# A change to a kernel

A Trainium2 kernel in Tile for eight cores. Each change is traced through the code before it is run; then its result is given, and at the end why.

## The kernel

This version passes the check below.

~~~python
import contextlib
import numpy as np
import ml_dtypes
import concourse.bass as bass
from concourse import mybir
from concourse.libnrt import PhysicalAddress, get_dma_mask_from_physical, logical_to_physical_core_id
AF = mybir.ActivationFunctionType
OP = mybir.AluOpType
BF = mybir.dt.bfloat16
F32 = mybir.dt.float32
F16 = mybir.dt.float16
U32 = mybir.dt.uint32
I32 = mybir.dt.int32
E = mybir.EngineType
def _route(arm, rank):
    dst = logical_to_physical_core_id(arm.logical - arm.logical % 8 + rank, arm.node_id_4, trn_type="TRN2")
    return PhysicalAddress.from_phys(dst), get_dma_mask_from_physical(arm.pa.phys, dst)
def _arrivals(arm):
    phys = [logical_to_physical_core_id(arm.logical - arm.logical % 8 + r, arm.node_id_4, trn_type="TRN2") for r in range(8)]
    return sum(bin(get_dma_mask_from_physical(p, phys[0])).count("1") for p in phys[1:])
def input_shard_spec():
    return {"L0_attn_x": (("core_a", "core_b", "hbm"), None, None)}
def _consts():
    P = 128
    r = np.arange(P)
    ident = np.eye(P, dtype=np.float32)
    swap = np.where(r < 64, r, 64 + (r - 64 + 32) % 64)
    perm = np.zeros((P, P), np.float32)
    perm[swap, r] = 1.0
    ff = (r[:, None] % 64 == r[None, :] % 64).astype(np.float32)
    flip = np.zeros((P, P), np.float32)
    flip[r, (r // 64) * 64 + 63 - r % 64] = 1.0
    ones = np.ones((P, P), np.float32)
    ut = (r[:, None] < r[None, :]).astype(np.float32)
    half = 32
    pos = np.arange(512, dtype=np.float32)
    inv = (np.float32(10000.0) ** (-np.arange(half, dtype=np.float32) / np.float32(half))).astype(np.float32)
    sinu = pos[:, None] * inv[None, :]
    sin, cos = np.sin(sinu).T, np.cos(sinu).T
    cs = np.concatenate([cos, cos, -sin, sin], 0)
    one0 = np.zeros((P, P), np.float32)
    one0[0] = 1.0
    cen = np.eye(256, dtype=np.float32) - np.float32(1 / 256)
    cen = np.concatenate([cen[:P], cen[P:]], 1)
    a = np.concatenate([ident, perm, cen], 1).astype(ml_dtypes.bfloat16)
    b = np.concatenate([ff, flip, cs, ones, ut, one0], 1).astype(ml_dtypes.bfloat16)
    iota2 = np.broadcast_to(np.arange(1024)[None], (P, 1024))
    iotat = np.broadcast_to(np.arange(512)[None], (P, 512))
    aux = np.zeros((P, 4, 4))
    aux[:, :, 0] = r[:, None] + 128 * np.arange(4)[None]
    h = np.concatenate([iota2, iotat, aux.reshape(P, 16)], 1).astype(np.float16)
    iota8 = np.broadcast_to(np.arange(8)[None], (P, 8))
    slotid = r[:, None] + 128 * np.arange(8)[None]
    f = np.concatenate([iota8, slotid], 1).astype(np.float32)
    return a, b, h, f
def kernel(tc, ins, outs):
    nc = tc.nc
    out = outs[0]
    I = {k.replace("L0_attn_", "").replace("L0_ffn_", "f_"): v for k, v in ins.items()}
    cd = [nc.inline_tensor(v, name=f"k_consts{i}") for i, v in enumerate(_consts())]
    rdram = nc.dram_tensor("k_rel", [1, 128], BF)
    V, S, G, T = nc.vector, nc.scalar, nc.gpsimd, nc.tensor
    def row2(ap):
        return ap.rearrange("(r c) -> r c", c=128)
    with (
        tc.sbuf_pool(name="w", bufs=1) as wp,
        tc.sbuf_pool(name="sb", bufs=2) as sb,
        tc.psum_pool(name="ps", bufs=1) as ps,
        contextlib.ExitStack() as es,
    ):
        def W(shape, dt, name):
            return wp.tile(shape, dt, name=name)
        def mm(shape=(128, 512), dt=F32):
            return ps.tile(list(shape), dt, name="mm", tag="mm", bufs=4)
        def tp(shape=(128, 1024), dt=BF):
            return ps.tile(list(shape), dt, name="tp", tag="tp", bufs=2)
        def ac(shape=(128, 2, 256), dt=F32):
            return ps.tile(list(shape), dt, name="ac", tag="ac", bufs=2)
        es.enter_context(tc.manual_schedule())
        vecA = W([32, 128], BF, "vecA")
        V.memset(vecA[:], 0.0)
        wu = W([128, 512], BF, "wu")
        V.memset(wu[:], 0.0)
        neghalf = W([128, 4], F32, "neghalf")
        G.memset(neghalf[:], -0.5)
        brow = W([128, 1280], BF, "brow")
        G.memset(brow[:], 0.0)
        q, q2, q3 = nc.sync, nc.scalar, nc.gpsimd
        x = W([128, 4, 256], BF, "x")
        ca = W([128, 768], BF, "ca")
        pe = W([1, 65], BF, "pe")
        wqk = W([128, 256], BF, "wqk")
        wv = W([128, 4, 256], BF, "wv")
        wg = W([128, 4, 256], BF, "wg")
        wo = W([128, 2, 512], BF, "wo")
        w2 = W([128, 256], BF, "w2")
        cb = W([128, 1152], BF, "cb")
        xs = I["x"][0].rearrange("(c p) d -> p c d", p=128)
        q.dma_start(out=x[:, 0:2, :], in_=xs[:, 0:2, :])
        q2.dma_start(out=ca[:], in_=cd[0][:, :])
        q.dma_start(out=x[:, 2:4, :], in_=xs[:, 2:4, :])
        q2.dma_start(out=vecA[9:11], in_=row2(I["ln1_w"]))
        q2.dma_start(out=vecA[11:13], in_=row2(I["ln1_b"]))
        q3.dma_start(out=w2[:], in_=I["ln2_w"][None, :].to_broadcast([128, 256]))
        q3.dma_start(out=pe[:], in_=I["pos_emb"][None, :])
        q.dma_start(out=wqk[:], in_=bass.AP(tensor=I["Wqk"], offset=0, ap=[[0, 2], [256, 64], [1, 256]]))
        q2.dma_start(out=vecA[0:1, 0:64], in_=I["bqk"][None, :])
        q.dma_start(out=wo[:], in_=I["Wo"].rearrange("(c p) d -> p c d", p=128))
        q.dma_start(out=vecA[1:5, 0:64], in_=I["gamma"][:, :])
        q.dma_start(out=vecA[5:9, 0:64], in_=I["beta"][:, :])
        S.preload_act_table_set("silu_and_others")
        ident, perm, cen = ca[:, 0:128], ca[:, 128:256], ca[:, 256:768].rearrange("p (k d) -> p k d", k=2)
        q.dma_start(out=wv[:], in_=I["Wv"].rearrange("(c p) d -> p c d", p=128))
        q.dma_start(out=vecA[17:19], in_=row2(I["bo"]))
        q.dma_start(out=vecA[13:17], in_=row2(I["bg"]))
        q.dma_start(out=wg[:], in_=I["Wg"].rearrange("(c p) d -> p c d", p=128))
        q.dma_start(out=brow[0:1, 0:512], in_=I["bv"][None, :])
        q.dma_start(out=cb[:], in_=cd[1][:, :])
        ff, flip, cs = cb[:, 0:128], cb[:, 128:256], cb[:, 256:768]
        ones, ut, one0 = cb[:, 768:896], cb[:, 896:1024], cb[:, 1024:1152]
        b2 = W([128, 256], BF, "b2")
        rel = W([1, 128], BF, "rel")
        vecB = W([88, 128], BF, "vecB")
        late = [lambda: q.dma_start(out=b2[:], in_=I["ln2_b"][None, :].to_broadcast([128, 256]))]
        q.dma_start(out=vecB[64:72], in_=row2(I["f_bfc_s"]))
        q.dma_start(out=vecB[0:64], in_=I["f_bfc"].rearrange("e (r c) -> (e r) c", c=128))
        q.dma_start(out=vecB[72:88], in_=I["f_bproj"].rearrange("e (r c) -> (e r) c", c=128))
        q.dma_start(out=brow[0:1, 1024:1280], in_=I["f_bproj_s"][None, :])
        wr = W([128, 2, 8], BF, "wr")
        late[0]()
        q.dma_start(out=wr[:], in_=I["f_Wr"].rearrange("(c p) e -> p c e", p=128))
        ch = W([128, 1552], F16, "ch")
        cf = W([128, 16], F32, "cf")
        iota, iotat, aux = ch[:, 0:1024], ch[:, 1024:1536], ch[:, 1536:1552].rearrange("p (c a) -> p c a", c=4)
        iota8, slotid = cf[:, 0:8], cf[:, 8:16]
        every = [W([128, 8, 512], BF, f"every{h}") for h in range(2)]
        vg = W([128, 8, 512], BF, "vg")
        xga = W([128, 2, 1536], BF, "xga")
        yTa = W([128, 2, 1536], BF, "yTa")
        yte = [W([128, 2, 512], BF, f"yte{i}") for i in range(3)]
        def bn(c, src, st, mv):
            V.bn_stats(st[:, c, :], src)
            V.bn_aggr(mv[:, c, :], st[:, c, :])
        def rstd(mv, cs_):
            n = cs_.stop - cs_.start
            ve = sb.tile([128, n], F32, name="ve", bufs=4)
            V.tensor_scalar(ve[:], mv[:, cs_, 1], 1e-5, None, OP.add)
            rs = sb.tile([128, n], F32, name="rs", bufs=8)
            G.tensor_tensor(rs[:], ve[:], neghalf[:, 0:n], OP.pow)
            return rs
        def transp(dst, blocks, idn, eng):
            t = tp()
            for n, b in enumerate(blocks):
                T.transpose(t[:, 128 * n : 128 * n + 128], b, ident if idn is None else idn)
            eng(dst, t[:, : 128 * len(blocks)])
        def flat(t):
            return t[:].rearrange("p a b -> p (a b)")
        def warm(n, after=None):
            p = tp((128, 512), F32)
            if after is not None:
                T.matmul(p[0:2, 0:2], after, after, start=True, stop=True)
            for _ in range(n):
                T.matmul(p[:], wu[:, 0:128], wu[:], start=True, stop=True)
        warm(10)
        st = W([128, 4, 6], F32, "st1")
        mv = W([128, 4, 2], F32, "mv1")
        xn = W([128, 4, 256], BF, "xn")
        rss = []
        for h in range(2):
            for c in (2 * h, 2 * h + 1):
                bn(c, x[:, c, :], st, mv)
            rss.append(rstd(mv, slice(2 * h, 2 * h + 2)))
        G.tensor_copy(rel[:], pe[:, 32:33].to_broadcast([1, 128]))
        G.tensor_copy(rel[:, 63:96], pe[:, 0:33])
        G.tensor_copy(rel[:, 31:63], pe[:, 32:0:-1])
        hank = W([128, 64], BF, "hank")
        wfc, wpj = [], []
        srcs = [(I["f_Wfc_s"], I["f_Wproj_s"])] + [(I["f_Wfc"][e], I["f_Wproj"][e]) for e in range(8)]
        for e in range(9):
            a = W([128, 2, 1024], BF, f"wfc{e}")
            if e == 0:
                q.dma_start(out=rdram[0:1, 0:128], in_=rel[:, 0:128])
            q.dma_start(out=a[:], in_=srcs[e][0].rearrange("(c p) h -> p c h", p=128))
            if e == 0:
                q.dma_start(out=hank[:], in_=bass.AP(tensor=rdram, offset=0, ap=[[0, 2], [1, 64], [1, 64]]))
                q.dma_start(out=cf[:], in_=cd[3][:, :])
                q.dma_start(out=ch[:], in_=cd[2][:, :])
            b = W([128, 8, 256], BF, f"wpj{e}")
            q.dma_start(out=b[:], in_=srcs[e][1].rearrange("(c p) h -> p c h", p=128))
            wfc.append(a)
            wpj.append(b)
        im = W([128, 2, 256], BF, "im")
        woT = W([128, 4, 512], BF, "woT")
        wop = [None] * 4
        def wot(j, i):
            if i == 0:
                wop[j] = mm()
            for k in range(2):
                T.matmul(wop[j][:, 256 * i : 256 * i + 256], wo[:, k, 128 * j : 128 * j + 128], (im if i else cen)[:, k, :], start=k == 0, stop=k == 1)
        wqkT = W([128, 2, 128], BF, "wqkT")
        transp(flat(wqkT), [wqk[:, 128 * k : 128 * k + 128] for k in range(2)], perm, S.copy)
        xT = W([128, 2, 512], BF, "xT")
        xtp = [ac((128, 512), BF) for k in range(2)]
        def xnorm(c):
            V.tensor_scalar(xn[:, c, :], x[:, c, :], mv[:, c, 0:1], rss[c // 2][:, c % 2 : c % 2 + 1], OP.subtract, OP.mult)
            for k in range(2):
                T.transpose(xtp[k][:, 128 * c : 128 * c + 128], xn[:, c, 128 * k : 128 * k + 128], ident)
        xnorm(0)
        xnorm(1)
        wot(0, 0)
        wot(1, 0)
        V.tensor_tensor(im[:], cen, w2[:, None, :].to_broadcast([128, 2, 256]), OP.mult)
        xnorm(2)
        xnorm(3)
        V.tensor_copy(vecA[0:9, 64:96], vecA[0:9, 32:64])
        V.tensor_copy(vecA[0:9, 96:128], vecA[0:9, 0:32])
        cA = W([128, 32], F32, "cA")
        t = tp()
        T.transpose(t[:, 0:32], vecA[:], ident[0:32, 0:32])
        V.tensor_copy(cA[:], t[:, 0:32])
        V.tensor_scalar(xT[:, 0, :], xtp[0][:], cA[:, 9:10], cA[:, 11:12], OP.mult, OP.add)
        S.activation(xT[:, 1, :], xtp[1][:], AF.Identity, scale=cA[:, 10:11], bias=cA[:, 12:13])
        wvT = W([128, 2, 512], BF, "wvT")
        transp(flat(wvT), [wv[:, j, 128 * k : 128 * k + 128] for k in range(2) for j in range(4)], None, V.tensor_copy)
        wot(0, 1)
        S.copy(woT[:, 0, :], wop[0][:])
        u_ps = ac((128, 512))
        for k in range(2):
            T.matmul(u_ps[:], wqkT[:, k, :], xT[:, k, :], start=k == 0, stop=k == 1)
        u = W([128, 512], BF, "u")
        S.activation(u[:], u_ps[:], AF.Silu, bias=cA[:, 0:1])
        wgT = W([128, 2, 512], BF, "wgT")
        transp(flat(wgT), [wg[:, j, 128 * k : 128 * k + 128] for k in range(2) for j in range(4)], None, V.tensor_copy)
        bob = W([128, 2], BF, "bob")
        G.tensor_copy(bob[:], cA[:, 17:19])
        TT = {}
        def head(h):
            tt = W([128, 512], BF, f"T{h}")
            V.tensor_scalar(tt[:], u[:], cA[:, 1 + h : 2 + h], cA[:, 5 + h : 6 + h], OP.mult, OP.add)
            V.tensor_tensor(tt[:], tt[:], cs, OP.mult)
            TT[h] = tt
        v = vg[:, 0:4, :]
        gT = vg[:, 4:8, :]
        def val(c):
            p = mm()
            for k in range(2):
                T.matmul(p[:], xT[:, k, 128 * c : 128 * c + 128], wvT[:, k, :], start=k == 0, stop=False)
            T.matmul(p[:], one0, brow[:, 0:512], start=False, stop=True)
            S.activation(v[:, c, :], p[:], AF.Silu)
        def gate(j):
            p = mm()
            for k in range(2):
                T.matmul(p[:], wgT[:, k, 128 * j : 128 * j + 128], xT[:, k, :], start=k == 0, stop=k == 1)
            S.activation(gT[:, j, :], p[:], AF.Silu, bias=cA[:, 13 + j : 14 + j])
        wot(1, 1)
        val(0)
        S.copy(woT[:, 1, :], wop[1][:])
        head(2)
        val(1)
        head(0)
        kf = W([128, 512], BF, "kf")
        kfp = ac((128, 512))
        T.matmul(kfp[:], ff, TT[2][:], start=True, stop=True)
        S.copy(kf[:], kfp[:])
        val(2)
        head(3)
        for i in range(2):
            wot(2, i)
        V.tensor_copy(woT[:, 2, :], wop[2][:])
        val(3)
        bias = W([128, 128], F32, "bias")
        V.memset(bias[:], -1e30)
        bp = tp((128, 64), F32)
        T.matmul(bp[:], flip, hank[:], start=True, stop=True)
        V.tensor_copy(bias[0:64, 0:64], bp[0:64])
        V.tensor_copy(bias[64:128, 64:128], bp[64:128])
        p = mm()
        for c in range(4):
            s_ = slice(128 * c, 128 * c + 128)
            T.matmul(p[:, s_], kf[:, s_], TT[0][:, s_], start=True, stop=True)
        z = W([128, 4, 128], F32, "z")
        V.scalar_tensor_tensor(z[:], p[:].rearrange("p (a b) -> p a b", a=4), 1.0 / 64, bias[:, None, :].to_broadcast([128, 4, 128]), OP.mult, OP.add)
        at = W([128, 4, 128], BF, "at")
        V.scalar_tensor_tensor(at[:], z[:], 0.0, z[:], OP.max, OP.mult)
        lk = W([128, 4, 128], BF, "lk")
        p = mm()
        for c in range(4):
            s_ = slice(128 * c, 128 * c + 128)
            T.matmul(p[:, s_], TT[3][:, s_], ff, start=True, stop=True)
        S.copy(flat(lk), p[:])
        gate(0)
        for i in range(2):
            wot(3, i)
        V.tensor_copy(woT[:, 3, :], wop[3][:])
        kvp = mm()
        for c in range(4):
            T.matmul(kvp[:], lk[:, c, :], v[:, c, :], start=c == 0, stop=c == 3)
        kv = W([128, 512], BF, "kv")
        S.mul(kv[:], kvp[:], 1.0 / 512)
        head(1)
        gate(1)
        p = tp((128, 512), F32)
        for i, m in enumerate((cen, im)):
            for k in range(2):
                T.matmul(p[0:1, 256 * i : 256 * i + 256], bob[:, k : k + 1], m[:, k, :], start=k == 0, stop=k == 1)
        gate(2)
        gate(3)
        S.copy(brow[0:1, 512:1024], p[0:1, :])
        gd = W([128, 4, 512], BF, "gd")
        for j in range(4):
            p = mm()
            T.matmul(p[:], kv[:, 128 * j : 128 * j + 128], TT[1][:], start=True, stop=False)
            for c in range(4):
                T.matmul(p[:, 128 * c : 128 * c + 128], v[:, c, 128 * j : 128 * j + 128], at[:, c, :], start=False, stop=c == 3)
            V.tensor_tensor(gd[:, j, :], p[:], gT[:, j, :], OP.mult)
        cB = W([128, 88], F32, "cB")
        t = tp()
        T.transpose(t[:, 0:88], vecB[:], ident[0:88, 0:88])
        S.copy(cB[:], t[:, 0:88])
        S.preload_act_table_set("gelu_apprx_tanh_and_others")
        xb = W([128, 4, 256], F32, "xb")
        G.tensor_tensor(xb[:], x[:], b2[:, None, :].to_broadcast([128, 4, 256]), OP.add)
        x2 = wv
        x2T = wvT
        y1 = W([128, 4, 256], F32, "y1")
        sq = W([128, 256], F32, "sq")
        st2, mv2 = W([128, 4, 6], F32, "st2"), W([128, 4, 2], F32, "mv2")
        st3, mv3 = W([128, 4, 6], F32, "st3"), W([128, 4, 2], F32, "mv3")
        rsq, rs3 = [None] * 2, [None] * 2
        aoc = [None] * 2
        aow = [None] * 2
        def outproj(h):
            for i, dst in ((0, aoc), (1, aow)):
                ao = dst[h] = mm((128, 2, 256))
                for c in (2 * h, 2 * h + 1):
                    T.matmul(ao[:, c % 2, :], one0, brow[:, 512 + 256 * i : 768 + 256 * i], start=True, stop=False)
                    for j in range(4):
                        T.matmul(ao[:, c % 2, :], gd[:, j, 128 * c : 128 * c + 128], woT[:, j, 256 * i : 256 * i + 256], start=False, stop=j == 3)
        def stats(h):
            ao = aoc[h]
            S.activation(sq[:], ao[:, 1, :], AF.Square, scale=1.0 / 16, accum_out=mv2[:, 2 * h + 1, 1:2])
            bn(2 * h, ao[:, 0, :], st2, mv2)
            rsq[h] = rstd(mv2, slice(2 * h, 2 * h + 2))
        def resid(c):
            V.scalar_tensor_tensor(y1[:, c, :], aow[c // 2][:, c % 2, :], rsq[c // 2][:, c % 2 : c % 2 + 1], xb[:, c, :], OP.mult, OP.add)
        def norm(c):
            V.tensor_scalar(x2[:, c, :], y1[:, c, :], mv3[:, c, 0:1], rs3[c // 2][:, c % 2 : c % 2 + 1], OP.subtract, OP.mult)
        def x2t(h):
            t = tp((128, 2, 256))
            for i in range(2):
                for k in range(2):
                    T.transpose(t[:, k, 128 * i : 128 * i + 128], x2[:, 2 * h + i, 128 * k : 128 * k + 128], ident)
            (V.tensor_copy if h else S.copy)(x2T[:, :, 256 * h : 256 * h + 256], t[:])
        hs = every[0]
        def logits(h):
            for c in (2 * h, 2 * h + 1):
                for k in range(2):
                    T.matmul(lg[:, c, :], x2T[:, k, 128 * c : 128 * c + 128], wr[:, k, :], start=k == 0, stop=k == 1)
        def shared_fc(j, h):
            p = mm((128, 256))
            s_ = slice(256 * h, 256 * h + 256)
            for k in range(2):
                T.matmul(p[:], wfc[0][:, k, 128 * j : 128 * j + 128], x2T[:, k, s_], start=k == 0, stop=k == 1)
            S.activation(hs[:, j, s_], p[:], AF.Gelu_apprx_tanh, bias=cB[:, 64 + j : 65 + j])
        outproj(0)
        stats(0)
        outproj(1)
        resid(0)
        resid(1)
        bn(0, y1[:, 0, :], st3, mv3)
        bn(1, y1[:, 1, :], st3, mv3)
        rs3[0] = rstd(mv3, slice(0, 2))
        stats(1)
        warm(6)
        norm(0)
        norm(1)
        lg = ac((128, 4, 8))
        x2t(0)
        resid(2)
        resid(3)
        bn(2, y1[:, 2, :], st3, mv3)
        bn(3, y1[:, 3, :], st3, mv3)
        rs3[1] = rstd(mv3, slice(2, 4))
        norm(2)
        norm(3)
        logits(0)
        for j in range(6):
            shared_fc(j, 0)
        x2t(1)
        logits(1)
        for j in range(6, 8):
            shared_fc(j, 0)
        for j in range(3):
            shared_fc(j, 1)
        mx = W([128, 4, 8], F32, "mx")
        mi = W([128, 4, 8], U32, "mi")
        for c in range(4):
            V.max(mx[:, c, :], lg[:, c, :])
        for c in range(4):
            V.max_index(mi[:, c, :], mx[:, c, :], lg[:, c, :])
        ef = W([128, 4, 2], F32, "ef")
        V.tensor_copy(ef[:], mi[:, :, 0:2])
        i8 = iota8[:, None, None, :].to_broadcast([128, 4, 2, 8])
        eb = ef[:, :, :, None].to_broadcast([128, 4, 2, 8])
        mk = W([128, 2, 4, 2, 8], BF, "mk")
        V.tensor_tensor(mk[:, 0], i8, eb, OP.is_equal)
        V.tensor_tensor(mk[:, 1], i8, eb, OP.is_gt)
        sel = W([128, 2, 4, 8], BF, "sel")
        mkf = mk[:].rearrange("p t c i e -> p (t c) i e")
        V.tensor_tensor(sel[:].rearrange("p t c e -> p (t c) e"), mkf[:, :, 0, :], mkf[:, :, 1, :], OP.add)
        d = W([128, 4], F32, "d")
        V.tensor_tensor(d[:], mx[:, :, 0], mx[:, :, 1], OP.subtract)
        th = W([128, 4], F32, "th")
        S.activation(th[:], d[:], AF.Tanh, scale=0.5)
        rk = tp((128, 6, 8), F32)
        for c in range(4):
            for c2 in range(4):
                T.matmul(rk[:, c, :], ones, sel[:, 1, c2, :], start=c2 == 0, stop=False)
            for c2 in range(c):
                T.matmul(rk[:, c, :], ones, sel[:, 0, c2, :], start=False, stop=False)
            T.matmul(rk[:, c, :], ut, sel[:, 0, c, :], start=False, stop=True)
        for c in range(4):
            T.matmul(rk[:, 4:6, :], ones, sel[:, :, c, :], start=c == 0, stop=c == 3)
        tmp = W([128, 4, 2, 8], F32, "tmp")
        V.tensor_tensor(tmp[:], mk[:, 0], rk[:, 0:4, None, :].to_broadcast([128, 4, 2, 8]), OP.mult)
        sl = W([128, 4, 2], F32, "sl")
        V.tensor_reduce(sl[:], tmp[:], axis=mybir.AxisListType.X, op=OP.add)
        ssum, sdif = W([128, 4], F32, "ssum"), W([128, 4], F32, "sdif")
        V.tensor_tensor(ssum[:], sl[:, :, 0], sl[:, :, 1], OP.add)
        G.tensor_copy(aux[:, :, 1], sl[:, :, 0])
        G.tensor_copy(aux[:, :, 2], th[:])
        G.tensor_scalar(aux[:, :, 3], th[:], -0.5, 0.5, OP.mult, OP.add)
        Pm = every[1][:].rearrange("p (c a) f -> p c (a f)", a=2).bitcast(F16)
        pa = [sb.tile([128, 1024], F16, name="pa", bufs=3) for _ in range(3)]
        for j in range(3, 8):
            shared_fc(j, 1)
        for c in (2, 3):
            S.activation(pa[c - 1][:], iota, AF.Abs, bias=ssum[:, c : c + 1], scale=-2.0)
        for c in range(2):
            V.tensor_scalar(pa[0][:], iota, sl[:, c, 0:1], None, OP.is_equal)
            V.tensor_scalar(Pm[:, c, :], iota, sl[:, c, 1:2], None, OP.is_equal)
            V.tensor_tensor(Pm[:, c, :], Pm[:, c, :], pa[0][:], OP.add)
            if c == 0:
                V.tensor_tensor(sdif[:], sl[:, :, 0], sl[:, :, 1], OP.subtract)
                V.scalar_tensor_tensor(sdif[:], sdif[:], -1.0, sdif[:], OP.mult, OP.max)
                cnt = W([1, 16], I32, "cnt")
                V.tensor_scalar(cnt[:, 0:8], rk[0:1, 4, :], 1.0, None, OP.max)
                V.tensor_copy(cnt[:, 8:16], rk[0:1, 5, :])
        for c in (2, 3):
            V.tensor_scalar(Pm[:, c, :], pa[c - 1][:], sdif[:, c : c + 1], None, OP.is_equal)
        G.memset(xga[:, :, 1024:1536], 0.0)
        for t in yte:
            G.memset(t[:], 0.0)
        acc = [ac() for h in range(2)]
        for h in range(2):
            T.matmul(acc[h][:], one0, brow[:, None, 1024:1280].to_broadcast([128, 2, 256]), start=True, stop=False, skip_group_check=True)
        def shared_proj(c):
            for k in range(2):
                yield T.matmul(acc[c % 2][:, c // 2, 128 * k : 128 * k + 128], x2T[:, k, 128 * c : 128 * c + 128], ident, start=False, stop=False, skip_group_check=True)
            for j in range(8):
                yield T.matmul(acc[c % 2][:, c // 2, :], hs[:, j, 128 * c : 128 * c + 128], wpj[0][:, j, :], start=False, stop=False, skip_group_check=True)
        for c in range(2):
            for _ in shared_proj(c):
                pass
        filler = (m for c in (2, 3) for m in shared_proj(c))
        why = "counts of at most 512 tokens, clamped to at least 1 on the device"
        vals = []
        for h in range(2):
            _, vv = nc.values_load_multi_w_load_instructions(cnt[0:1, 4 * h : 4 * h + 4], engines=(E.PE, E.Activation, E.DVE), min_val=1, max_val=512, skip_runtime_bounds_check_because=why)
            vals += list(vv)
        why = "sums of the counts of at most 1024 pairs"
        offs = []
        for h in range(2):
            _, vv = nc.values_load_multi_w_load_instructions(cnt[0:1, 8 + 4 * h : 12 + 4 * h], engines=(E.DVE,), min_val=0, max_val=1024, skip_runtime_bounds_check_because=why)
            offs += list(vv)
        for e in range(8):
            for eng in (T, S, V):
                eng.move_shape([eng.shape_register(e)], [[(1, vals[e])]])
        tc.no_sync_barrier()
        gp = [[mm() for k in range(2)] for s in range(2)]
        for c in range(4):
            for s in range(2):
                for k in range(2):
                    T.matmul(gp[s][k][:], x2[:, c, 128 * k : 128 * k + 128], Pm[:, c, 512 * s : 512 * s + 512], start=c == 0, stop=c == 3)
        for s in range(2):
            for k in range(2):
                (S.copy if k else V.tensor_copy)(xga[:, k, 512 * s : 512 * s + 512], gp[s][k][:])
        ax_ps = tp((128, 8, 4), F32)
        for b in range(8):
            for c in range(4):
                T.matmul(ax_ps[:, b, :], Pm[:, c, 128 * b : 128 * b + 128], aux[:, c, :], start=c == 0, stop=c == 3)
        ax = W([128, 8, 4], F32, "ax")
        xge, hTs, pp = [None] * 8, [None] * 8, [None] * 8
        def fetch(e):
            if e == 0:
                xge[e] = xga
                return
            t = sb.tile([128, 2, 512], BF, name="xge", bufs=3)
            V.tensor_copy(t[:], xga[:, :, bass.ds(offs[e], 512)])
            xge[e] = t
        def fc(e, j):
            pr, ar = T.shape_register(e), S.shape_register(e)
            if j == 0:
                hTs[e] = sb.tile([128, 8, 512], BF, name="hT")
            p = mm()
            for k in range(2):
                T.matmul(p[:].shape_from_register(pr), wfc[1 + e][:, k, 128 * j : 128 * j + 128], xge[e][:, k, 0:512].shape_from_register(pr), start=k == 0, stop=k == 1)
            S.activation(hTs[e][:, j, :].shape_from_register(ar), p[:].shape_from_register(ar), AF.Gelu_apprx_tanh, bias=cB[:, 8 * e + j : 8 * e + j + 1])
        def proj(e, j):
            pr = T.shape_register(e)
            if j == 0:
                pp[e] = [tp((128, 512), F32) for k in range(2)]
            for k in range(2):
                T.matmul(pp[e][k][:].shape_from_register(pr), wpj[1 + e][:, j, 128 * k : 128 * k + 128], hTs[e][:, j, :].shape_from_register(pr), start=j == 0, stop=j == 7)
        def collect(e):
            dr = V.shape_register(e)
            dst = yTa if e == 0 else yte[e % 3]
            for k in range(2):
                V.tensor_scalar(dst[:, k, 0:512].shape_from_register(dr), pp[e][k][:].shape_from_register(dr), cB[:, 72 + 2 * e + k : 73 + 2 * e + k], None, OP.add)
            if e > 0:
                V.tensor_copy(yTa[:, :, bass.ds(offs[e], 512)], dst[:])
        fetch(0)
        fetch(1)
        V.tensor_copy(ax[:], ax_ps[:])
        gt = W([128, 8], F32, "gt")
        V.tensor_tensor(gt[:], ax[:, :, 1], slotid, OP.is_equal)
        V.tensor_tensor(gt[:], gt[:], ax[:, :, 2], OP.mult)
        V.tensor_tensor(gt[:], gt[:], ax[:, :, 3], OP.add)
        Gm = vg
        fetch(2)
        for j in range(8):
            fc(0, j)
            for _ in range(2):
                next(filler, None)
        def expert(e):
            for j in range(10):
                if e < 7 and j < 8:
                    fc(e + 1, j)
                if j > 1:
                    proj(e, j - 2)
                if e == 0:
                    next(filler, None)
            if e + 3 < 8:
                fetch(e + 3)
            G.tensor_scalar(Gm[:, e, :], iotat, ax[:, e, 0:1], gt[:, e : e + 1], OP.is_equal, OP.mult)
            collect(e)
        expert(0)
        cc = es.enter_context(tc.collective(replica_groups=[list(range(8))], shared_outs=[t[:] for t in every], sems=4))
        for e in range(1, 8):
            expert(e)
        y = gd[:].rearrange("p a (b d) -> p (a b) d", d=256)
        for b in range(4):
            t = mm((128, 512), BF)
            for i in range(2):
                for k in range(2):
                    s_ = 256 * b + 128 * i
                    T.transpose(t[:, 256 * i + 128 * k : 256 * i + 128 * k + 128], yTa[:, k, s_ : s_ + 128], ident)
            (S.copy if b % 2 else V.tensor_copy)(y[:, 2 * b : 2 * b + 2, :].rearrange("p a b -> p (a b)"), t[:])
        mine = [W([128, 256], BF, f"mine{c}") for c in range(4)]
        yf = y1
        st4, mv4 = W([128, 4, 6], F32, "st4"), W([128, 4, 2], F32, "mv4")
        rs4 = [None] * 4
        def combine(c):
            a = acc[c % 2][:, c // 2, :]
            for b in range(8):
                T.matmul(a, Gm[:, b, 128 * c : 128 * c + 128], y[:, b, :], start=False, stop=b == 7, skip_group_check=True)
            S.copy(yf[:, c, :], a)
            bn(c, a, st4, mv4)
            rs4[c] = rstd(mv4, slice(c, c + 1))
        def send(c):
            V.tensor_scalar(mine[c][:], yf[:, c, :], mv4[:, c, 0:1], rs4[c][:], OP.subtract, OP.mult)
            rows = out[:, 128 * c : 128 * c + 128, :].rearrange("r p d -> p r d")
            dst = every[c // 2][:, :, 256 * (c % 2) : 256 * (c % 2) + 256]
            for arm in tc.SwitchCoreId([E.Pool, E.SP]):
                rank = arm.logical % 8
                if rank:
                    pa, mask = _route(arm, 0)
                    cc.remote_dma(dst[:, rank, :], mine[c][:], remote_sem=cc.sems[c], pid=pa.pnc, routing_id=pa.rid, dma_engine_mask=mask)
                else:
                    if c == 0:
                        cc.wait_entry_barrier(synchronizes=[t[:] for t in every])
                    nc.sync.dma_start(out=rows[:, 0], in_=mine[c][:])
                    cc.wait_inc(cc.sems[c], _arrivals(arm), acquire=[dst])
                    nc.sync.dma_start(out=rows[:, 1:8], in_=dst[:, 1:8, :])
        combine(0)
        combine(1)
        send(0)
        combine(2)
        send(1)
        combine(3)
        send(2)
        send(3)
~~~

## The check

Each version is built for the chip and then run in the instruction-level simulator with its race detector on. The run must end, and the outputs must be finite and agree with the reference within bounds. A version can fail by a data race, a semaphore race, a deadlock, NaN or inf, wrong values, a read of memory that it has not written, or a refusal by the build. The simulator fills memory that was never written with NaN and refuses most reads of bytes that still belong to an earlier tile. Tile gives a tile its slot at its first write; tiles of one tag take their slots in the order in which the code first writes them, while other ready work may be reordered; a deadlock over slots is found when the kernel is built.

## Change 1, to the kernel above

~~~diff
--- before.py
+++ after.py
@@ -79,6 +79,11 @@
         es.enter_context(tc.manual_schedule())
         vecA = W([32, 128], BF, "vecA")
         V.memset(vecA[:], 0.0)
+        lnw = W([32, 128], BF, "lnw")
+        V.memset(lnw[:], 0.0)
+        S.preload_act_table_set("sqrt_and_others")
+        eps = W([128, 1], F32, "eps")
+        V.memset(eps[:], 1e-5)
         wu = W([128, 512], BF, "wu")
         V.memset(wu[:], 0.0)
         neghalf = W([128, 4], F32, "neghalf")
@@ -97,10 +102,10 @@
         cb = W([128, 1152], BF, "cb")
         xs = I["x"][0].rearrange("(c p) d -> p c d", p=128)
         q.dma_start(out=x[:, 0:2, :], in_=xs[:, 0:2, :])
-        q2.dma_start(out=ca[:], in_=cd[0][:, :])
-        q.dma_start(out=x[:, 2:4, :], in_=xs[:, 2:4, :])
-        q2.dma_start(out=vecA[9:11], in_=row2(I["ln1_w"]))
-        q2.dma_start(out=vecA[11:13], in_=row2(I["ln1_b"]))
+        q2.dma_start(out=x[:, 2:4, :], in_=xs[:, 2:4, :])
+        q.dma_start(out=ca[:], in_=cd[0][:, :])
+        q2.dma_start(out=lnw[0:2], in_=row2(I["ln1_w"]))
+        q2.dma_start(out=lnw[2:4], in_=row2(I["ln1_b"]))
         q3.dma_start(out=w2[:], in_=I["ln2_w"][None, :].to_broadcast([128, 256]))
         q3.dma_start(out=pe[:], in_=I["pos_emb"][None, :])
         q.dma_start(out=wqk[:], in_=bass.AP(tensor=I["Wqk"], offset=0, ap=[[0, 2], [256, 64], [1, 256]]))
@@ -108,7 +113,6 @@
         q.dma_start(out=wo[:], in_=I["Wo"].rearrange("(c p) d -> p c d", p=128))
         q.dma_start(out=vecA[1:5, 0:64], in_=I["gamma"][:, :])
         q.dma_start(out=vecA[5:9, 0:64], in_=I["beta"][:, :])
-        S.preload_act_table_set("silu_and_others")
         ident, perm, cen = ca[:, 0:128], ca[:, 128:256], ca[:, 256:768].rearrange("p (k d) -> p k d", k=2)
         q.dma_start(out=wv[:], in_=I["Wv"].rearrange("(c p) d -> p c d", p=128))
         q.dma_start(out=vecA[17:19], in_=row2(I["bo"]))
@@ -143,11 +147,14 @@
             V.bn_aggr(mv[:, c, :], st[:, c, :])
         def rstd(mv, cs_):
             n = cs_.stop - cs_.start
-            ve = sb.tile([128, n], F32, name="ve", bufs=4)
-            V.tensor_scalar(ve[:], mv[:, cs_, 1], 1e-5, None, OP.add)
             rs = sb.tile([128, n], F32, name="rs", bufs=8)
-            G.tensor_tensor(rs[:], ve[:], neghalf[:, 0:n], OP.pow)
+            G.scalar_tensor_tensor(rs[:], mv[:, cs_, 1], 1e-5, neghalf[:, 0:n], OP.add, OP.pow)
             return rs
+        def sd(mv, cs_):
+            n = cs_.stop - cs_.start
+            r = sb.tile([128, n], F32, name="sd", bufs=8)
+            S.activation(r[:], mv[:, cs_, 1], AF.Sqrt, bias=eps[:])
+            return r
         def transp(dst, blocks, idn, eng):
             t = tp()
             for n, b in enumerate(blocks):
@@ -169,7 +176,8 @@
         for h in range(2):
             for c in (2 * h, 2 * h + 1):
                 bn(c, x[:, c, :], st, mv)
-            rss.append(rstd(mv, slice(2 * h, 2 * h + 2)))
+            rss.append(sd(mv, slice(2 * h, 2 * h + 2)))
+        S.preload_act_table_set("silu_and_others")
         G.tensor_copy(rel[:], pe[:, 32:33].to_broadcast([1, 128]))
         G.tensor_copy(rel[:, 63:96], pe[:, 0:33])
         G.tensor_copy(rel[:, 31:63], pe[:, 32:0:-1])
@@ -189,41 +197,40 @@
             q.dma_start(out=b[:], in_=srcs[e][1].rearrange("(c p) h -> p c h", p=128))
             wfc.append(a)
             wpj.append(b)
-        im = W([128, 2, 256], BF, "im")
-        woT = W([128, 4, 512], BF, "woT")
-        wop = [None] * 4
-        def wot(j, i):
-            if i == 0:
-                wop[j] = mm()
-            for k in range(2):
-                T.matmul(wop[j][:, 256 * i : 256 * i + 256], wo[:, k, 128 * j : 128 * j + 128], (im if i else cen)[:, k, :], start=k == 0, stop=k == 1)
+        woT = W([128, 4, 256], BF, "woT")
+        def wot(jj):
+            p = mm((128, 2, 256))
+            for j in (2 * jj, 2 * jj + 1):
+                for k in range(2):
+                    T.matmul(p[:, j % 2, :], wo[:, k, 128 * j : 128 * j + 128], cen[:, k, :], start=k == 0, stop=k == 1)
+            return p
         wqkT = W([128, 2, 128], BF, "wqkT")
-        transp(flat(wqkT), [wqk[:, 128 * k : 128 * k + 128] for k in range(2)], perm, S.copy)
+        transp(flat(wqkT), [wqk[:, 128 * k : 128 * k + 128] for k in range(2)], perm, V.tensor_copy)
         xT = W([128, 2, 512], BF, "xT")
         xtp = [ac((128, 512), BF) for k in range(2)]
         def xnorm(c):
-            V.tensor_scalar(xn[:, c, :], x[:, c, :], mv[:, c, 0:1], rss[c // 2][:, c % 2 : c % 2 + 1], OP.subtract, OP.mult)
+            V.tensor_scalar(xn[:, c, :], x[:, c, :], mv[:, c, 0:1], rss[c // 2][:, c % 2 : c % 2 + 1], OP.subtract, OP.divide)
             for k in range(2):
                 T.transpose(xtp[k][:, 128 * c : 128 * c + 128], xn[:, c, 128 * k : 128 * k + 128], ident)
         xnorm(0)
         xnorm(1)
-        wot(0, 0)
-        wot(1, 0)
-        V.tensor_tensor(im[:], cen, w2[:, None, :].to_broadcast([128, 2, 256]), OP.mult)
         xnorm(2)
         xnorm(3)
+        cL = W([128, 32], F32, "cL")
+        t = tp()
+        T.transpose(t[:, 0:32], lnw[:], ident[0:32, 0:32])
+        V.tensor_copy(cL[:], t[:, 0:32])
+        V.tensor_scalar(xT[:, 0, :], xtp[0][:], cL[:, 0:1], cL[:, 2:3], OP.mult, OP.add)
+        S.activation(xT[:, 1, :], xtp[1][:], AF.Identity, scale=cL[:, 1:2], bias=cL[:, 3:4])
+        wop = [wot(0)]
         V.tensor_copy(vecA[0:9, 64:96], vecA[0:9, 32:64])
         V.tensor_copy(vecA[0:9, 96:128], vecA[0:9, 0:32])
         cA = W([128, 32], F32, "cA")
         t = tp()
         T.transpose(t[:, 0:32], vecA[:], ident[0:32, 0:32])
         V.tensor_copy(cA[:], t[:, 0:32])
-        V.tensor_scalar(xT[:, 0, :], xtp[0][:], cA[:, 9:10], cA[:, 11:12], OP.mult, OP.add)
-        S.activation(xT[:, 1, :], xtp[1][:], AF.Identity, scale=cA[:, 10:11], bias=cA[:, 12:13])
         wvT = W([128, 2, 512], BF, "wvT")
         transp(flat(wvT), [wv[:, j, 128 * k : 128 * k + 128] for k in range(2) for j in range(4)], None, V.tensor_copy)
-        wot(0, 1)
-        S.copy(woT[:, 0, :], wop[0][:])
         u_ps = ac((128, 512))
         for k in range(2):
             T.matmul(u_ps[:], wqkT[:, k, :], xT[:, k, :], start=k == 0, stop=k == 1)
@@ -252,9 +259,8 @@
             for k in range(2):
                 T.matmul(p[:], wgT[:, k, 128 * j : 128 * j + 128], xT[:, k, :], start=k == 0, stop=k == 1)
             S.activation(gT[:, j, :], p[:], AF.Silu, bias=cA[:, 13 + j : 14 + j])
-        wot(1, 1)
         val(0)
-        S.copy(woT[:, 1, :], wop[1][:])
+        S.copy(woT[:, 0:2, :], wop[0][:])
         head(2)
         val(1)
         head(0)
@@ -264,9 +270,8 @@
         S.copy(kf[:], kfp[:])
         val(2)
         head(3)
-        for i in range(2):
-            wot(2, i)
-        V.tensor_copy(woT[:, 2, :], wop[2][:])
+        wop.append(wot(1))
+        V.tensor_copy(woT[:, 2:4, :], wop[1][:])
         val(3)
         bias = W([128, 128], F32, "bias")
         V.memset(bias[:], -1e30)
@@ -289,9 +294,6 @@
             T.matmul(p[:, s_], TT[3][:, s_], ff, start=True, stop=True)
         S.copy(flat(lk), p[:])
         gate(0)
-        for i in range(2):
-            wot(3, i)
-        V.tensor_copy(woT[:, 3, :], wop[3][:])
         kvp = mm()
         for c in range(4):
             T.matmul(kvp[:], lk[:, c, :], v[:, c, :], start=c == 0, stop=c == 3)
@@ -299,50 +301,51 @@
         S.mul(kv[:], kvp[:], 1.0 / 512)
         head(1)
         gate(1)
-        p = tp((128, 512), F32)
-        for i, m in enumerate((cen, im)):
-            for k in range(2):
-                T.matmul(p[0:1, 256 * i : 256 * i + 256], bob[:, k : k + 1], m[:, k, :], start=k == 0, stop=k == 1)
+        p = tp((128, 256), F32)
+        for k in range(2):
+            T.matmul(p[0:1, :], bob[:, k : k + 1], cen[:, k, :], start=k == 0, stop=k == 1)
         gate(2)
         gate(3)
-        S.copy(brow[0:1, 512:1024], p[0:1, :])
+        S.copy(brow[0:1, 512:768], p[0:1, :])
         gd = W([128, 4, 512], BF, "gd")
-        for j in range(4):
-            p = mm()
-            T.matmul(p[:], kv[:, 128 * j : 128 * j + 128], TT[1][:], start=True, stop=False)
-            for c in range(4):
-                T.matmul(p[:, 128 * c : 128 * c + 128], v[:, c, 128 * j : 128 * j + 128], at[:, c, :], start=False, stop=c == 3)
-            V.tensor_tensor(gd[:, j, :], p[:], gT[:, j, :], OP.mult)
+        def attend(h):
+            s_ = slice(256 * h, 256 * h + 256)
+            for jj in range(2):
+                p = mm((128, 2, 256))
+                for i in range(2):
+                    j = 2 * jj + i
+                    T.matmul(p[:, i, :], kv[:, 128 * j : 128 * j + 128], TT[1][:, s_], start=True, stop=False)
+                    for c in range(2):
+                        T.matmul(p[:, i, 128 * c : 128 * c + 128], v[:, 2 * h + c, 128 * j : 128 * j + 128], at[:, 2 * h + c, :], start=False, stop=c == 1)
+                V.tensor_tensor(gd[:, 2 * jj : 2 * jj + 2, s_], p[:], gT[:, 2 * jj : 2 * jj + 2, s_], OP.mult)
         cB = W([128, 88], F32, "cB")
-        t = tp()
-        T.transpose(t[:, 0:88], vecB[:], ident[0:88, 0:88])
-        S.copy(cB[:], t[:, 0:88])
-        S.preload_act_table_set("gelu_apprx_tanh_and_others")
         xb = W([128, 4, 256], F32, "xb")
         G.tensor_tensor(xb[:], x[:], b2[:, None, :].to_broadcast([128, 4, 256]), OP.add)
         x2 = wv
         x2T = wvT
         y1 = W([128, 4, 256], F32, "y1")
         sq = W([128, 256], F32, "sq")
-        st2, mv2 = W([128, 4, 6], F32, "st2"), W([128, 4, 2], F32, "mv2")
+        mv2 = W([128, 4, 2], F32, "mv2")
         st3, mv3 = W([128, 4, 6], F32, "st3"), W([128, 4, 2], F32, "mv3")
-        rsq, rs3 = [None] * 2, [None] * 2
-        aoc = [None] * 2
-        aow = [None] * 2
+        rsq, rs3, aoc = [None] * 2, [None] * 2, [None] * 2
         def outproj(h):
-            for i, dst in ((0, aoc), (1, aow)):
-                ao = dst[h] = mm((128, 2, 256))
-                for c in (2 * h, 2 * h + 1):
-                    T.matmul(ao[:, c % 2, :], one0, brow[:, 512 + 256 * i : 768 + 256 * i], start=True, stop=False)
-                    for j in range(4):
-                        T.matmul(ao[:, c % 2, :], gd[:, j, 128 * c : 128 * c + 128], woT[:, j, 256 * i : 256 * i + 256], start=False, stop=j == 3)
+            ao = aoc[h] = mm((128, 2, 256))
+            for c in (2 * h, 2 * h + 1):
+                T.matmul(ao[:, c % 2, :], one0, brow[:, 512:768], start=True, stop=False)
+                for j in range(4):
+                    T.matmul(ao[:, c % 2, :], gd[:, j, 128 * c : 128 * c + 128], woT[:, j, :], start=False, stop=j == 3)
+            for c in (2 * h, 2 * h + 1):
+                S.activation(sq[:], ao[:, c % 2, :], AF.Square, scale=1.0 / 16, accum_out=mv2[:, c, 1:2])
+            rsq[h] = rstd(mv2, slice(2 * h, 2 * h + 2))
+        def scale(h):
+            V.tensor_tensor(y1[:, 2 * h : 2 * h + 2, :], aoc[h][:], w2[:, None, :].to_broadcast([128, 2, 256]), OP.mult)
+        def resid(h):
+            for c in (2 * h, 2 * h + 1):
+                V.scalar_tensor_tensor(y1[:, c, :], y1[:, c, :], rsq[h][:, c % 2 : c % 2 + 1], xb[:, c, :], OP.mult, OP.add)
         def stats(h):
-            ao = aoc[h]
-            S.activation(sq[:], ao[:, 1, :], AF.Square, scale=1.0 / 16, accum_out=mv2[:, 2 * h + 1, 1:2])
-            bn(2 * h, ao[:, 0, :], st2, mv2)
-            rsq[h] = rstd(mv2, slice(2 * h, 2 * h + 2))
-        def resid(c):
-            V.scalar_tensor_tensor(y1[:, c, :], aow[c // 2][:, c % 2, :], rsq[c // 2][:, c % 2 : c % 2 + 1], xb[:, c, :], OP.mult, OP.add)
+            for c in (2 * h, 2 * h + 1):
+                bn(c, y1[:, c, :], st3, mv3)
+            rs3[h] = rstd(mv3, slice(2 * h, 2 * h + 2))
         def norm(c):
             V.tensor_scalar(x2[:, c, :], y1[:, c, :], mv3[:, c, 0:1], rs3[c // 2][:, c % 2 : c % 2 + 1], OP.subtract, OP.mult)
         def x2t(h):
@@ -350,7 +353,7 @@
             for i in range(2):
                 for k in range(2):
                     T.transpose(t[:, k, 128 * i : 128 * i + 128], x2[:, 2 * h + i, 128 * k : 128 * k + 128], ident)
-            (V.tensor_copy if h else S.copy)(x2T[:, :, 256 * h : 256 * h + 256], t[:])
+            V.tensor_copy(x2T[:, :, 256 * h : 256 * h + 256], t[:])
         hs = every[0]
         def logits(h):
             for c in (2 * h, 2 * h + 1):
@@ -362,42 +365,43 @@
             for k in range(2):
                 T.matmul(p[:], wfc[0][:, k, 128 * j : 128 * j + 128], x2T[:, k, s_], start=k == 0, stop=k == 1)
             S.activation(hs[:, j, s_], p[:], AF.Gelu_apprx_tanh, bias=cB[:, 64 + j : 65 + j])
+        attend(0)
+        attend(1)
         outproj(0)
+        scale(0)
+        outproj(1)
+        t = tp()
+        T.transpose(t[:, 0:88], vecB[:], ident[0:88, 0:88])
+        S.copy(cB[:], t[:, 0:88])
+        S.preload_act_table_set("gelu_apprx_tanh_and_others")
+        warm(6)
+        resid(0)
         stats(0)
-        outproj(1)
-        resid(0)
+        scale(1)
         resid(1)
-        bn(0, y1[:, 0, :], st3, mv3)
-        bn(1, y1[:, 1, :], st3, mv3)
-        rs3[0] = rstd(mv3, slice(0, 2))
         stats(1)
-        warm(6)
         norm(0)
         norm(1)
         lg = ac((128, 4, 8))
         x2t(0)
-        resid(2)
-        resid(3)
-        bn(2, y1[:, 2, :], st3, mv3)
-        bn(3, y1[:, 3, :], st3, mv3)
-        rs3[1] = rstd(mv3, slice(2, 4))
         norm(2)
         norm(3)
+        mx = W([128, 4, 8], F32, "mx")
+        mi = W([128, 4, 8], U32, "mi")
+        def top(h):
+            for c in (2 * h, 2 * h + 1):
+                V.max(mx[:, c, :], lg[:, c, :])
+            for c in (2 * h, 2 * h + 1):
+                V.max_index(mi[:, c, :], mx[:, c, :], lg[:, c, :])
         logits(0)
-        for j in range(6):
+        for j in range(4):
             shared_fc(j, 0)
         x2t(1)
         logits(1)
-        for j in range(6, 8):
+        top(0)
+        top(1)
+        for j in range(4, 8):
             shared_fc(j, 0)
-        for j in range(3):
-            shared_fc(j, 1)
-        mx = W([128, 4, 8], F32, "mx")
-        mi = W([128, 4, 8], U32, "mi")
-        for c in range(4):
-            V.max(mx[:, c, :], lg[:, c, :])
-        for c in range(4):
-            V.max_index(mi[:, c, :], mx[:, c, :], lg[:, c, :])
         ef = W([128, 4, 2], F32, "ef")
         V.tensor_copy(ef[:], mi[:, :, 0:2])
         i8 = iota8[:, None, None, :].to_broadcast([128, 4, 2, 8])
@@ -408,21 +412,27 @@
         sel = W([128, 2, 4, 8], BF, "sel")
         mkf = mk[:].rearrange("p t c i e -> p (t c) i e")
         V.tensor_tensor(sel[:].rearrange("p t c e -> p (t c) e"), mkf[:, :, 0, :], mkf[:, :, 1, :], OP.add)
+        for j in range(4):
+            shared_fc(j, 1)
         d = W([128, 4], F32, "d")
         V.tensor_tensor(d[:], mx[:, :, 0], mx[:, :, 1], OP.subtract)
         th = W([128, 4], F32, "th")
         S.activation(th[:], d[:], AF.Tanh, scale=0.5)
         rk = tp((128, 6, 8), F32)
         for c in range(4):
-            for c2 in range(4):
-                T.matmul(rk[:, c, :], ones, sel[:, 1, c2, :], start=c2 == 0, stop=False)
-            for c2 in range(c):
-                T.matmul(rk[:, c, :], ones, sel[:, 0, c2, :], start=False, stop=False)
-            T.matmul(rk[:, c, :], ut, sel[:, 0, c, :], start=False, stop=True)
+            T.matmul(rk[:, 0:5, :], ones, sel[:, 1, c, None, :].to_broadcast([128, 5, 8]), start=c == 0, stop=False, skip_group_check=True)
+        T.matmul(rk[:, 5, :], ones, sel[:, 0, 0, :], start=True, stop=False, skip_group_check=True)
         for c in range(4):
-            T.matmul(rk[:, 4:6, :], ones, sel[:, :, c, :], start=c == 0, stop=c == 3)
+            T.matmul(rk[:, 1 + c, :], ut, sel[:, 0, c, :], start=False, stop=False, skip_group_check=True)
+            if c < 3:
+                T.matmul(rk[:, 2 + c : 5, :], ones, sel[:, 0, c, None, :].to_broadcast([128, 3 - c, 8]), start=False, stop=c == 2, skip_group_check=True)
+            if c:
+                T.matmul(rk[:, 5, :], ones, sel[:, 0, c, :], start=False, stop=c == 3, skip_group_check=True)
+        cnt = W([1, 16], I32, "cnt")
+        V.tensor_scalar(cnt[:, 0:8], rk[0:1, 5, :], 1.0, None, OP.max)
+        V.tensor_copy(cnt[:, 8:16], rk[0:1, 0, :])
         tmp = W([128, 4, 2, 8], F32, "tmp")
-        V.tensor_tensor(tmp[:], mk[:, 0], rk[:, 0:4, None, :].to_broadcast([128, 4, 2, 8]), OP.mult)
+        V.tensor_tensor(tmp[:], mk[:, 0], rk[:, 1:5, None, :].to_broadcast([128, 4, 2, 8]), OP.mult)
         sl = W([128, 4, 2], F32, "sl")
         V.tensor_reduce(sl[:], tmp[:], axis=mybir.AxisListType.X, op=OP.add)
         ssum, sdif = W([128, 4], F32, "ssum"), W([128, 4], F32, "sdif")
@@ -432,7 +442,7 @@
         G.tensor_scalar(aux[:, :, 3], th[:], -0.5, 0.5, OP.mult, OP.add)
         Pm = every[1][:].rearrange("p (c a) f -> p c (a f)", a=2).bitcast(F16)
         pa = [sb.tile([128, 1024], F16, name="pa", bufs=3) for _ in range(3)]
-        for j in range(3, 8):
+        for j in range(4, 8):
             shared_fc(j, 1)
         for c in (2, 3):
             S.activation(pa[c - 1][:], iota, AF.Abs, bias=ssum[:, c : c + 1], scale=-2.0)
@@ -443,9 +453,6 @@
             if c == 0:
                 V.tensor_tensor(sdif[:], sl[:, :, 0], sl[:, :, 1], OP.subtract)
                 V.scalar_tensor_tensor(sdif[:], sdif[:], -1.0, sdif[:], OP.mult, OP.max)
-                cnt = W([1, 16], I32, "cnt")
-                V.tensor_scalar(cnt[:, 0:8], rk[0:1, 4, :], 1.0, None, OP.max)
-                V.tensor_copy(cnt[:, 8:16], rk[0:1, 5, :])
         for c in (2, 3):
             V.tensor_scalar(Pm[:, c, :], pa[c - 1][:], sdif[:, c : c + 1], None, OP.is_equal)
         G.memset(xga[:, :, 1024:1536], 0.0)
@@ -533,21 +540,22 @@
             for _ in range(2):
                 next(filler, None)
         def expert(e):
-            for j in range(10):
+            for j in range(12):
                 if e < 7 and j < 8:
                     fc(e + 1, j)
-                if j > 1:
-                    proj(e, j - 2)
+                if j > 3:
+                    proj(e, j - 4)
                 if e == 0:
                     next(filler, None)
+            G.tensor_scalar(Gm[:, e, :], iotat, ax[:, e, 0:1], gt[:, e : e + 1], OP.is_equal, OP.mult)
+            collect(e)
             if e + 3 < 8:
                 fetch(e + 3)
-            G.tensor_scalar(Gm[:, e, :], iotat, ax[:, e, 0:1], gt[:, e : e + 1], OP.is_equal, OP.mult)
-            collect(e)
         expert(0)
         cc = es.enter_context(tc.collective(replica_groups=[list(range(8))], shared_outs=[t[:] for t in every], sems=4))
         for e in range(1, 8):
             expert(e)
+        S.preload_act_table_set("sqrt_and_others")
         y = gd[:].rearrange("p a (b d) -> p (a b) d", d=256)
         for b in range(4):
             t = mm((128, 512), BF)
@@ -564,11 +572,11 @@
             a = acc[c % 2][:, c // 2, :]
             for b in range(8):
                 T.matmul(a, Gm[:, b, 128 * c : 128 * c + 128], y[:, b, :], start=False, stop=b == 7, skip_group_check=True)
+            bn(c, a, st4, mv4)
             S.copy(yf[:, c, :], a)
-            bn(c, a, st4, mv4)
-            rs4[c] = rstd(mv4, slice(c, c + 1))
+            rs4[c] = sd(mv4, slice(c, c + 1))
         def send(c):
-            V.tensor_scalar(mine[c][:], yf[:, c, :], mv4[:, c, 0:1], rs4[c][:], OP.subtract, OP.mult)
+            V.tensor_scalar(mine[c][:], yf[:, c, :], mv4[:, c, 0:1], rs4[c][:], OP.subtract, OP.divide)
             rows = out[:, 128 * c : 128 * c + 128, :].rearrange("r p d -> p r d")
             dst = every[c // 2][:, :, 256 * (c % 2) : 256 * (c % 2) + 256]
             for arm in tc.SwitchCoreId([E.Pool, E.SP]):
~~~

### Trace

1. Hunks in order.
 - New `lnw`, `eps`; sqrt table preload.
 - `x` second half and `ca` swap queues; the ln1 rows go to `lnw[0:4]`.
 - Silu preload moves behind the new `sd` activations.
 - `rstd` becomes one GpSimd instruction; `sd` gives square roots, paired with `OP.divide`.
 - `im` goes; `woT` is [128,4,256]; `wot(jj)` fills one `mm` bank; `cL` carries the ln1 columns.
 - `brow` row shrinks to 512:768; `attend(h)` replaces the four-j loop; `outproj`, `scale`, `resid`, `stats` are rebuilt.
 - `top(h)` and the shared_fc splits move.
 - `rk` columns are renumbered and its matmuls rewritten; `cnt` moves up.
 - `expert` loops to 12, and `fetch` follows `collect`; sqrt preload near the end; `combine` and `send` use `sd` and divide.

2. `lnw`: `V.memset(lnw[:], 0.0)` covers 32 rows, then DMAs fill rows 0-1 and 2-3. The transpose gives columns 0,1 = weight and 2,3 = bias. `xT[:,0]` uses 0 and 2, `xT[:,1]` uses 1 and 3. Matches. `vecA` rows 9-12 are now zeros and their columns have no reader; 0-8 and 13-18 are still loaded by the same names.

3. `sd`: is every operand written? `eps` is memset before, and `mv[:, cs_, 1]` comes from `bn_aggr`. Square root of variance plus 1e-5 followed by divide equals the former product with the power -0.5. Allocations of tag `sd` are 2 + 4 = 6 under `bufs=8`. `G.scalar_tensor_tensor` reads SBUF only (`mv` and `neghalf`, both [128,2]), so no PSUM touches GpSimd. Its form is (mv + 1e-5) ** -0.5, which agrees with the old pair.

4. Activation tables: `AF.Square` in `outproj` now runs before the gelu preload, under the silu set. The Trainium skill's ScalarE page lists square among the 1-ULP functions and says cheap ones fill every set; it also says the back end places a load before an activation that needs one. Nothing here forms a fault.

5. `wot`: `wot(0)` writes `p[:,0,:]` and `p[:,1,:]`, two sequential groups in one bank. The second `start=True` clears bits of the first, but the first is complete and data stays. Copy shape [128,2,256] into `woT[:, 0:2, :]` agrees. `wop[0]` holds one of 4 `mm` slots until after `val(0)`; `val(0)` takes one more, so there is no cycle.

6. `attend(0)`, jj=0: i=0 opens `p[:,0,:]` with `start=True`, then adds two 128-column products at c=0,1 with `start=False`. Then i=1 opens the other half. Group i=0 gets no later matmul, so clearing its bits is harmless. For h=1, `v[:, 2+c]` and `at[:, 2+c]` select tokens 256-511, with `TT[1][:, 256:512]`. The product writes `gd[:, 0:2, s_]`, then `gd[:, 2:4, s_]`. All of `gd` is written before `outproj`.

7. `outproj`/`scale`/`resid`: each half opens and closes with `one0` times `brow[:, 512:768]`, which `S.copy(brow[0:1, 512:768], p[0:1, :])` writes. Both columns `mv2[:, c, 1:2]` are accumulator outputs with scale 1/16, so mean square over 256; `rstd` reads only index 1. `y1 = ao*w2`, then times `rsq` plus `xb`: the same value that `im` carried earlier. `stats(h)` reads `y1` after `resid(h)` and writes `rs3[h]` before `norm`.

8. `lg`: `top(0)`, `top(1)` come after `logits(1)`; all 32 columns are written. The `ac` slot returns before `acc` opens.

9. `rk`, intended layout: column block 0 = total of sel[1] (the expert's offset), blocks 1-4 = offset plus rank within the expert, for chunk c in block 1+c, block 5 = counts. The tile is 6×8 fp32 = 192 bytes, within one PSUM bank, on all four quadrants.
 First loop: c=0 has `start=True` over `rk[:, 0:5, :]`: bank bits cleared, 40 columns overwritten, their bits set. c=1,2,3 add. Blocks 0-4 now hold the offset O.
 Next: `T.matmul(rk[:, 5, :], ones, sel[:, 0, 0, :], start=True, stop=False, skip_group_check=True)`. Does this disturb blocks 0-4? The Trainium skill's PSUM page states that a first matmul clears the written bits of the whole 2 KiB bank on the quadrants it writes, whichever bytes it covers, and leaves the data. So bits of columns 0-39 become clear; only columns 40-47 are set afterwards.

10. Following it on, the second loop.
 c=0: `T.matmul(rk[:, 1, :], ut, sel[:, 0, 0, :], start=False…)` meets clear bits and overwrites: block 1 = ut·sel0, O lost. Then `rk[:, 2:5, :]` with ones·sel0 also overwrites: blocks 2-4 = count of chunk 0, O lost.
 c=1: `rk[:, 2, :]` bits are now set, so it adds; `rk[:, 3:5, :]` adds; block 5 adds.
 c=3: block 4 adds its ut product; block 5 adds and stops.
 Final: block 0 = O (data kept), block 5 = right counts, blocks 1-4 = rank within the expert without O. Matmuls complete in program order, so this holds on every schedule, and `skip_group_check=True` switches off a group check for these lines.

11. Consequence: `tmp` uses `rk[:, 1:5…]`, so `sl` is the rank from 0 for every expert. `Pm` then places the first token of each of up to eight experts in slot 0, and so on; gathered columns are sums of several tokens. `offs` still comes from block 0, so expert e > 0 reads at O[e], mostly beyond the crowded low slots, where `Pm` columns are largely empty. `aux` gathers become sums, and `gt`'s equality with `slotid` mostly fails. Everything stays finite: zero columns, bias-driven gelu outputs, then a norm with 1e-5. `cnt` stays 1..512 and `offs` 0..1024, so no bound is broken.

12. Remaining places. `expert`: j=0..11, `proj(e, j-4)` covers 0..7 for j=4..11; `fc(e+1, 0..7)`. hT uses e and e+1, 2 slots. `xge` with 3 slots: `fetch(4)` reuses the slot of expert 1, whose `fc` ran inside `expert(0)`. `pp` takes both `tp` slots at j=4, after `collect(e-1)` was issued. The filler generator has 20 items; 16 go in the fc(0) loop, 4 in expert(0). `combine`: `bn` and `S.copy` both read bank `a`; Tile orders two engines on one bank.

13. Forecast: the build and the run should reach the end, with no space, slot or ordering fault seen. The certain fault is the second `start=True` within the open `rk` bank, which drops the expert offsets from every slot number. The mixture output would be missing for most tokens, finite but far from the reference. The remaining doubt is whether the simulator clears bits over the whole bank as the chip does.

Verdict before the run: it gives wrong values (chance of passing: 9 in 100).

### Result

The version was refused by the build.

~~~text
ValueError: I-450: Engine Pool is invalid for TensorScalarPtr instruction. Must be DVE. A scalar_tensor_tensor runs only on the Vector engine (DVE), and the compiler refuses the program. Use nc.vector.scalar_tensor_tensor
~~~

## Trying a fix

I-450 names engine Pool and a TensorScalarPtr instruction. The only such call on `G` is `G.scalar_tensor_tensor(rs[:], mv[:, cs_, 1], 1e-5, ...)` in `rstd`, put there by the change; step 3 checked its memories but not its engine. The other `scalar_tensor_tensor` calls are on `V`. A repair must supply (variance + 1e-5) ** -0.5 on engines that accept it; the earlier pair, a `V.tensor_scalar` add and a `G.tensor_tensor` power, already built, so only this line goes back. Behind the refusal stands the separate fault of steps 9 and 10: block 5's `start=True` clears the written bits of blocks 0 to 4. Closing block 5's group before blocks 0 to 4 open keeps the new layout, and their later start leaves block 5's data intact.

~~~diff
--- before.py
+++ after.py
@@ -149,5 +149,7 @@
             n = cs_.stop - cs_.start
             rs = sb.tile([128, n], F32, name="rs", bufs=8)
-            G.scalar_tensor_tensor(rs[:], mv[:, cs_, 1], 1e-5, neghalf[:, 0:n], OP.add, OP.pow)
+            ve = sb.tile([128, n], F32, name="ve", bufs=4)
+            V.tensor_scalar(ve[:], mv[:, cs_, 1], 1e-5, None, OP.add)
+            G.tensor_tensor(rs[:], ve[:], neghalf[:, 0:n], OP.pow)
             return rs
         def sd(mv, cs_):
@@ -421,12 +423,11 @@
         rk = tp((128, 6, 8), F32)
         for c in range(4):
+            T.matmul(rk[:, 5, :], ones, sel[:, 0, c, :], start=c == 0, stop=c == 3, skip_group_check=True)
+        for c in range(4):
             T.matmul(rk[:, 0:5, :], ones, sel[:, 1, c, None, :].to_broadcast([128, 5, 8]), start=c == 0, stop=False, skip_group_check=True)
-        T.matmul(rk[:, 5, :], ones, sel[:, 0, 0, :], start=True, stop=False, skip_group_check=True)
         for c in range(4):
-            T.matmul(rk[:, 1 + c, :], ut, sel[:, 0, c, :], start=False, stop=False, skip_group_check=True)
+            T.matmul(rk[:, 1 + c, :], ut, sel[:, 0, c, :], start=False, stop=c == 3, skip_group_check=True)
             if c < 3:
-                T.matmul(rk[:, 2 + c : 5, :], ones, sel[:, 0, c, None, :].to_broadcast([128, 3 - c, 8]), start=False, stop=c == 2, skip_group_check=True)
-            if c:
-                T.matmul(rk[:, 5, :], ones, sel[:, 0, c, :], start=False, stop=c == 3, skip_group_check=True)
+                T.matmul(rk[:, 2 + c : 5, :], ones, sel[:, 0, c, None, :].to_broadcast([128, 3 - c, 8]), start=False, stop=False, skip_group_check=True)
         cnt = W([1, 16], I32, "cnt")
         V.tensor_scalar(cnt[:, 0:8], rk[0:1, 5, :], 1.0, None, OP.max)
~~~

No `scalar_tensor_tensor` is left on `G`. The four `rstd` calls take four small `ve` tiles under `bufs=4`, and `im` and half of `woT` have freed more space. In `rk`, block 5 is complete before the bank's bits are cleared, and no start falls between the offsets and the ranks. What remains open is another refusal of a new form, such as `OP.divide` with a pointer scalar, or an ordering fault that the first refusal hid. Chance of passing: 80 in 100.

The patched version stopped with an error in the simulator.

~~~text
concourse.bass_interp.WorkerFailure: Worker process crashed during simulation: 1 (exit code 1), 2 (exit code 1), 3 (exit code 1), 4 (exit code 1), 5 (exit code 1), 6 (exit code 1), 7 (exit code 1), 8 (exit code 1)
Worker 1 raised NotImplementedError: DVE TensorScalarPtr wait:S[Activation_88]>=1 out=[dt.bfloat16@xn_178_set:[[1024, 128], [1, 256]]] in=[dt.bfloat16@x_118_set:[[1024, 128], [1, 256]], dt.float32@mv1_177_set:[[8, 128], [1, 1]], dt.float32@sd_183_set:[[2, 128], [1, 1]]] op0=AluOpType.subtract reverse0=False op1=AluOpType.divide reverse1=False apply_transpose=False is_tensor_scalar_addr=False is_scalar_tensor_tensor=False is_tensor_tensor_scan=False negate_second_output=False  update:S[DVE_88]++1 layer=timed_kernel: divide has no VectorE implementation on trn2 (neuron-cc rejects it); use GpSimd
(The other workers' errors are in this exception's `raised`, and on stderr.)
~~~

### A second try, on top of the first

The first fault is gone: the build passed, and a fault that it hid now shows. The `rk` lines are not yet judged, since the crash comes earlier. The message names a DVE TensorScalarPtr with out `xn`, ins `x`, `mv1` and `sd`, op0 subtract and op1 divide, and says divide has no VectorE implementation on trn2. That is `xnorm`, where the change turned `OP.mult` into `OP.divide` because `sd` returns a square root and no longer its inverse; `send` has the same slip. A repair must give both an available operation. One `V.reciprocal` inside `sd` mends both users, touches at most two columns per call, and leaves the square root on ScalarE. Both then multiply again.

~~~diff
--- before.py
+++ after.py
@@ -157,4 +157,5 @@
             r = sb.tile([128, n], F32, name="sd", bufs=8)
             S.activation(r[:], mv[:, cs_, 1], AF.Sqrt, bias=eps[:])
+            V.reciprocal(r[:], r[:])
             return r
         def transp(dst, blocks, idn, eng):
@@ -212,5 +213,5 @@
         xtp = [ac((128, 512), BF) for k in range(2)]
         def xnorm(c):
-            V.tensor_scalar(xn[:, c, :], x[:, c, :], mv[:, c, 0:1], rss[c // 2][:, c % 2 : c % 2 + 1], OP.subtract, OP.divide)
+            V.tensor_scalar(xn[:, c, :], x[:, c, :], mv[:, c, 0:1], rss[c // 2][:, c % 2 : c % 2 + 1], OP.subtract, OP.mult)
             for k in range(2):
                 T.transpose(xtp[k][:, 128 * c : 128 * c + 128], xn[:, c, 128 * k : 128 * k + 128], ident)
@@ -578,5 +579,5 @@
             rs4[c] = sd(mv4, slice(c, c + 1))
         def send(c):
-            V.tensor_scalar(mine[c][:], yf[:, c, :], mv4[:, c, 0:1], rs4[c][:], OP.subtract, OP.divide)
+            V.tensor_scalar(mine[c][:], yf[:, c, :], mv4[:, c, 0:1], rs4[c][:], OP.subtract, OP.mult)
             rows = out[:, 128 * c : 128 * c + 128, :].rearrange("r p d -> p r d")
             dst = every[c // 2][:, :, 256 * (c % 2) : 256 * (c % 2) + 256]
~~~

No `OP.divide` remains. The reciprocal works in place on a tile that the activation has just written, its input is at least the root of 1e-5, and Tile orders it before the multiplies, so no new tile or slot is needed. The main risk is that the crash came early in the run: the `rk` order, the expert loop and the sends have not yet been exercised in the simulator. Chance of passing: 84 in 100.

The patched version passed the check.

The run confirms both engine repairs together; the patched version was not run on a chip. The patch cures the fault that the build refused and the divide that stopped the simulator. The reordering of `rk` was never run alone, so the fault of steps 9 and 10 is not proven by a run. The patch gives up the single-instruction `rstd` and both divides, and keeps the square root on ScalarE.

## Why change 1 failed

The rule comes from the build's message: a `scalar_tensor_tensor` runs only on the Vector engine, wherever its operands lie. Before the change `rstd` kept to it, with the add as `V.tensor_scalar` and the power as `G.tensor_tensor`; the merge kept the engine of the second.

The runs showed a second fault, whose rule comes from the simulator's message: VectorE has no divide on trn2. Before the change `xnorm` and `send` both multiplied by an inverse root, so neither asked VectorE for a divide.

On a chip. The build refuses this version, so no program exists and nothing reaches a chip.

The trace in hindsight. Step 3 went wrong twice. It closed `G.scalar_tensor_tensor` with "reads SBUF only (`mv` and `neghalf`, both [128,2]), so no PSUM touches GpSimd". That tests operand memory and shape, and assumes that the engine accepts the instruction. The printed code gave the hint: the passing kernel issues its `scalar_tensor_tensor` calls only through `V`, so this was a new pairing to leave open. The step also accepted the divide on its arithmetic alone, though the passing kernel uses `OP.divide` nowhere; the simulator then stopped on it.

Step 13 then forecast that "the build and the run should reach the end", which the refusal contradicts. Steps 9 to 11 follow the PSUM page's rule on clearing written bits. The patched version reorders those matmuls, but no run tested the original order, so their outcome stays open.

Step 7 has a smaller slip: `one0` times `brow[:, 512:768]` only opens each half with `start=True`, and the `gd` product at `j == 3` closes it. Nothing in the results turns on that.

To carry over. When a change merges two instructions into one fused form, or brings in a new operation, check that the instruction and each of its operations exist on the engine it is issued from, apart from whether its operands lie in memory that the engine can reach. A pairing of engine with instruction or operation that the passing kernel never uses stays open until a rule closes it.
